# A change to a kernel

A Trainium2 kernel in raw Bass. Each change is traced through the code before it is run; then its result is given, and at the end why.

## The inputs

From the reference program:

~~~python
kernel_name = 'mk_vit_tower_d1_tok_img1024_r4_c116bf'
~~~

The reference program's inputs, by name, type and shape:

~~~text
x: float32 [64, 3, 64, 64]
L0_tok_W: float32 [256, 768]
L0_tok_b: float32 [256]
L0_tok_pos_emb: float32 [16, 256]
L0_attn_W_q: float32 [256, 256]
L0_attn_W_dkv: float32 [256, 64]
L0_attn_W_uk: float32 [64, 256]
L0_attn_W_uv: float32 [64, 256]
L0_attn_W_o: float32 [256, 256]
L0_attn_ln_gamma: float32 [64]
L0_attn_ln_beta: float32 [64]
L0_ffn_gate_w: float32 [8, 256]
L0_ffn_gate_bias: float32 [8]
L0_ffn_w1: float32 [8, 256, 256]
L0_ffn_w3: float32 [8, 256, 256]
L0_ffn_w2: float32 [8, 256, 256]
L0_ffn_sw1: float32 [512, 256]
L0_ffn_sw3: float32 [512, 256]
L0_ffn_sw2: float32 [256, 512]
~~~

## The kernel

This version passes the check below. Parts that the changes do not touch are left out, as marked.

~~~python
from contextlib import ExitStack
import numpy as np
import concourse.bass as bass
from concourse import mybir
F32 = mybir.dt.float32
I32 = mybir.dt.int32
ALU = mybir.AluOpType
ACT = mybir.ActivationFunctionType
AX = mybir.AxisListType
P = 128
IMAGES, CH, IMG, PS = 64, 3, 64, 16
NP = IMG // PS
T = NP * NP
D = 256
KD = D // P
FEAT = CH * PS * PS
KF = FEAT // P
HEADS, HD = 16, 16
HALF = 2
HPH = HEADS // HALF
LAT = 64
TOKENS = IMAGES * T
TILES = TOKENS // P
IPT = P // T
QG = 32
IPG = P // QG
GROUPS = IPT // IPG
E, INTER, TOPK = 8, 256, 2
KI = INTER // P
SINTER = 2 * INTER
KS = SINTER // P
SLOT_TILES = TOKENS * TOPK // P + E
EPS = 1e-5
RING = 4
BLOCKS = SLOT_TILES // RING
C_ID = 0
C_TRI = C_ID + P
C_ONE = C_TRI + P
C_CQ = C_ONE + P
C_SQ = C_CQ + HD
C_CK = C_SQ + HD
C_SK = C_CK + HD
C_CAUSAL = C_SK + HD
C_LT = C_CAUSAL + T
C_THR = C_LT + E * E
C_TILE = C_THR + E
C_MHALF = C_TILE + SLOT_TILES
C_HEAD = C_MHALF + 1
C_END = C_HEAD + HPH
R_POS = 0
R_B = R_POS + D
R_GAM = R_B + D
R_BET = R_GAM + LAT
R_BIAS = R_BET + LAT
R_END = R_BIAS + E
def bc(ap, n, at):
    pairs = [list(x) for x in ap.ap]
    shape = list(ap.shape)
    out = ap.unsqueeze(at)
    shape.insert(at, n)
    return out.broadcast_to(shape)
def tile(i, c):
    return 2 * i + c, c % 2, i + c // 2
def exists(g):
    return not isinstance(g, int) or 0 <= g < TILES
def later(n):
    return not isinstance(n, int) or n > 0
def stages(i, c):
    return {name: tile(i, c + ahead) for name, ahead in (("project", 3), ("spread", 2), ("attend", 1), ("close", 0))
            if exists(tile(i, c + ahead)[0])}
def slots(engine, slot):
    for c in range(-3, 1):
        slot(0, c)
    with engine.Fori(0, TILES // 2 - 2) as i:
        slot(i, 1)
        slot(i, 2)
    for c in range(TILES - 3, TILES):
        slot(0, c)
def build(nc, xp, w_emb, w_qd, w_kv, w_o, w_gs, w_s2, w_e13, w_e2, rows, consts, meta0, table0, out):
    ctx = ExitStack()
    with ctx:
        def sb(name, shape, dt=F32):
            return ctx.enter_context(nc.sbuf_tensor(name, shape, dt))
        def sem(name):
            return ctx.enter_context(nc.semaphore(name))
        bank = [ctx.enter_context(nc.psum_tensor(f"bank{i}", [P, 512], F32)) for i in range(8)]
        pj = [bank[0:2], bank[2:4]]
        at = [bank[4:6], bank[6:8]]
        xn_rows = nc.dram_tensor("xn_rows", (TOKENS, D), F32).ap()
        table = nc.dram_tensor("slot_table", (P * SLOT_TILES, 4), I32).ap()
        y_rows = nc.dram_tensor("y_rows", (TOKENS * TOPK + P * SLOT_TILES, D), F32).ap()
        wemb = sb("wemb", [P, KF, D])
# ... lines 93 to 99 left out
        cst = sb("cst", [P, C_END])
        row = sb("row", [P, R_END])
        ident = cst[:, C_ID:C_ID + P]
        xt = [sb(f"xt{u}", [P, KF, P]) for u in (0, 1)]
# ... lines 104 to 120 left out
        vx = [sb(f"vx{u}", [P, HALF * IPT, P]) for u in (0, 1)]
# ... lines 122 to 133 left out
        G = TILES * E
        rt = sb("rt", [P, 8, G])
        r5 = vx[1][:, 0:4, :].rearrange("p a b -> p (a b)")
        r6 = vx[1][:, 4:8, :].rearrange("p a b -> p (a b)")
        isk = sb("isk", [P, TOPK, G])
        sml = sb("sml", [P, 8, E])
# ... lines 140 to 147 left out
        def part(t, r, n):
            flat = t[:].rearrange("p a b c -> p (a b c)") if len(t.shape) == 4 else t[:].rearrange("p a b -> p (a b)")
            return flat[:, r * n:(r + 1) * n]
        xg = [part(vxT[0], r, D) for r in range(RING)]
        ye = [part(vxT[1], r, D) for r in range(RING)]
        xgT, et, eh, ehT = ([part(vx[0], 2 * n + r, D) for r in (0, 1)] for n in range(4))
        yg = [part(kx[r // 2], r % 2, 2 * TOPK * D).rearrange("p (g k d) -> p g k d", g=2, k=TOPK) for r in range(TILES // 2)]
        names = """ld_const ld_emb ld_qd ld_kv ld_o ld_s ld_e ld_init x_in0 x_in1 padded posb_ok
            emb h_ok h_stat h_aggr h_var h_rstd xn_ok xnT_ps xnT_ok qlat
            qc_ok qs_ok qr_ok l_stat l_aggr l_var l_rstd l_norm l_gam lat_ok latT_ps latT_ok qT_ps qT_ok
            k_ps kc_ok ks_ok kr_ok vT_ps vT_ok kT_ps kx_ok vx_ps vx_ok
            s_ps s_mask s_max s_sub s_exp s_sum s_rec pT_ps pT_ok pv_ps on_ok oT_ps oT_ok o_ps h2_ok
            h2_stat h2_aggr h2_var h2_rstd xn2_ok xn2T_ps xn2T_ok xn2T_kept xn2_free0 xn2_free1 g_ps lg_ok
            sh_ps sh_tanh sh_gate sh_ok hsT_ps hsT_ok z_ps acc_ok
            route d_max d_exp cnt_ps routed scattered tab_in et_ok
            gat0 gat1 gat2 gat3 xgT_ps xgT_ok eh_ps e_tanh e_gate eh_ok ehT_ps ehT_ok y_ps y_ok
            sct0 sct1 sct2 sct3 yg0 yg1 yg2 yg3 f_add f_ok out_a out_b""".split()
        s = {n: sem(n) for n in names}
        x_in = (s["x_in0"], s["x_in1"])
        xn2_free = (s["xn2_free0"], s["xn2_free1"])
        gat = [s[f"gat{r}"] for r in range(RING)]
        sct = [s[f"sct{r}"] for r in range(RING)]
        yg_in = [s[f"yg{r}"] for r in range(4)]
        PAIRS = TILES // 2
        steps_of = {"d": 0}
        block = ctx.enter_context(nc.Block())
        def heads(ap):
            return ap.rearrange("p (h j d) -> p h j d", h=HEADS, j=2)
        def by_head(ap):
            return ap.rearrange("p (h e) -> p h e", e=HD)
        @block.sync
        def _(sp):
            sp.dma_start(xt[0][:], xp[0]).then_inc(x_in[0], 16)
            sp.dma_start(cst[:], consts).then_inc(s["ld_const"], 16)
            sp.dma_start(row[:], rows).then_inc(s["ld_const"], 16)
            sp.dma_start(wqd[:], w_qd).then_inc(s["ld_qd"], 16)
            sp.dma_start(wkv[:], w_kv).then_inc(s["ld_kv"], 16)
            def patches(g):
                sp.wait_ge(s["emb"], g - 1)
                sp.dma_start(xt[g % 2][:], xp[g]).then_inc(x_in[g % 2], 16)
            patches(2)
            patches(3)
            sp.dma_start(wo[:], w_o).then_inc(s["ld_o"], 16)
            sp.dma_start(wgs[:], w_gs).then_inc(s["ld_s"], 16)
            sp.dma_start(ws2[:], w_s2).then_inc(s["ld_s"], 16)
            sp.dma_start(table, table0).then_inc(s["ld_init"], 16)
            sp.dma_start(meta[:], meta0).then_inc(s["ld_init"], 16)
            for g in range(TILES):
                if g + 4 < TILES:
                    patches(g + 4)
                sp.wait_ge(s["xn2_ok"], g + 1)
                sp.dma_start(xn_rows[g * P:(g + 1) * P, :], xn2[g % 2][:]).then_inc(xn2_free[g % 2], 16)
            sp.wait_ge(s["scattered"], 16 * TOPK * TILES)
            sp.dma_start(tb[:], table.rearrange("(p j) c -> p j c", p=P)).then_inc(s["tab_in"], 16)
            for r in range(RING):
                sp.wait_ge(sct[r], 16 * BLOCKS)
            y_tok = y_rows[0:TOKENS * TOPK, :].rearrange("(g p k) d -> p g k d", p=P, k=TOPK)
            for r in range(4):
                sp.dma_start(yg[r], y_tok[:, 2 * r:2 * r + 2]).then_inc(yg_in[r], 16)
            for g in range(0, TILES, 2):
                sp.wait_ge(s["f_ok"], g // 2 + 1)
                sp.dma_start(out[g * P:(g + 1) * P, :], acc[:, g, :]).then_inc(s["out_a"], 16)
            sp.wait_ge(s["out_a"], 16 * PAIRS)
            sp.wait_ge(s["out_b"], 16 * PAIRS)
        @block.gpsimd
        def _(pool):
            for u in (0, 1):
                nc.gpsimd.memset(qT[u][:, HALF * P:], 0.0).then_inc(s["padded"], 1)
                nc.gpsimd.memset(lat[u][:, LAT:], 0.0).then_inc(s["padded"], 1)
            for u in (0, 1):
                nc.gpsimd.memset(xn2[u][:, 0:1], 0.0).then_inc(xn2_free[u], 16)
            def rstd(u, g, src, tag):
                pool.wait_ge(s[tag + "_var"], g + 1)
                nc.gpsimd.tensor_tensor(st[u][:, src + 1:src + 2], st[u][:, src:src + 1], cst[:, C_MHALF:C_MHALF + 1],
                                        ALU.pow).then_inc(s[tag + "_rstd"], 1)
            def slot(i, c):
                now = stages(i, c)
                if "project" in now:
                    a, ua, _ = now["project"]
                    rstd(ua, a, 8, "h")
                if "close" in now:
                    o, uo, _ = now["close"]
                    rstd(uo, o, 32, "h2")
                if "project" in now:
                    rstd(ua, a, 20, "l")
            pool.wait_ge(s["ld_const"], 32)
            slots(pool, slot)
            pool.wait_ge(s["routed"], 1)
            pool.wait_ge(s["ld_init"], 32)
            for c in range(TOPK * TILES):
                nc.gpsimd.indirect_dma_start(
                    out=table, out_offset=bass.IndirectOffsetOnAxis(ap=ki[:, 3, c:c + 1], axis=0),
                    in_=meta[:, c, :], in_offset=None).then_inc(s["scattered"], 16)
            pool.wait_ge(s["tab_in"], 16)
            for u in (0, 1):
                pool.wait_ge(xn2_free[u], 16 * (1 + TILES // 2))
            def gather(j):
                nc.gpsimd.indirect_dma_start(
                    out=xg[j % RING], out_offset=None, in_=xn_rows,
                    in_offset=bass.IndirectOffsetOnAxis(ap=tb[:, j, 0:1], axis=0)).then_inc(gat[j % RING], 16)
            def scatter(j):
                pool.wait_ge(s["y_ok"], j + 1)
                nc.gpsimd.indirect_dma_start(
                    out=y_rows, out_offset=bass.IndirectOffsetOnAxis(ap=tb[:, j, 1:2], axis=0),
                    in_=ye[j % RING], in_offset=None).then_inc(sct[j % RING], 16)
            for j in range(RING):
                gather(j)
            for j in range(SLOT_TILES):
                if j + RING < SLOT_TILES:
                    pool.wait_ge(s["xgT_ps"], j + 1)
                    gather(j + RING)
                if j > 0:
                    scatter(j - 1)
            scatter(SLOT_TILES - 1)
        @block.scalar
        def _(act):
            act.dma_start(wemb[:], w_emb).then_inc(s["ld_emb"], 16)
            act.dma_start(xt[1][:], xp[1]).then_inc(x_in[1], 16)
            def copy(dst, src, ready, at, done):
                act.wait_ge(s[ready], at)
                nc.scalar.copy(dst, src).then_inc(s[done], 1)
            def v_blocks(u, g, hds):
                if hds[0] == 0:
                    act.wait_ge(s["padded"], 4)
                    act.wait_ge(s["vT_ps"], g + 1)
                for hd in hds:
                    m = nc.scalar.activation(vxT[u][:, :, hd, :], pj[u][0][:, 0:D].rearrange("p (a k) -> p a k", k=T),
                                             ACT.Copy, scale=cst[:, C_HEAD + hd:C_HEAD + hd + 1])
                if hds[-1] == HPH - 1:
                    m.then_inc(s["vT_ok"], 1)
            def vx_round(u, g, r):
                copy(vx[u][:, 4 * r:4 * r + 4, :].rearrange("p a b -> p (a b)"), pj[u][r % 2][:],
                     "vx_ps", 4 * g + r + 1, "vx_ok")
            def exp(u, g):
                act.wait_ge(s["s_sub"], g + 1)
                nc.scalar.activation(sc[u][:], sc[u][:], ACT.Exp).then_inc(s["s_exp"], 1)
            def pT_copy(u, g):
                copy(pT[u][:], at[u][1][:], "pT_ps", g + 1, "pT_ok")
            def oT_copy(u, g):
                copy(oT[u][:].rearrange("p (i q) -> p i q", q=T), at[u][1][:].rearrange("p (i q) -> p i q", q=QG)[:, :, 0:T],
                     "oT_ps", g + 1, "oT_ok")
            def slot(i, c):
                now = stages(i, c)
                if "spread" in now:
                    k, uk, _ = now["spread"]
                    copy(latT[uk][:], pj[uk][1][0:LAT, 0:P], "latT_ps", k + 1, "latT_ok")
                if "close" in now:
                    o, uo, _ = now["close"]
                    oT_copy(uo, o)
                if "spread" in now:
                    v_blocks(uk, k, (0, 1))
                if "project" in now:
                    a, ua, _ = now["project"]
                    copy(xnT[ua][:], pj[ua][1][:, 0:D], "xnT_ps", a + 1, "xnT_ok")
                if "spread" in now:
                    v_blocks(uk, k, (2, 3))
                if "attend" in now:
                    q, uq, _ = now["attend"]
                    exp(uq, q)
                if "spread" in now:
                    v_blocks(uk, k, (4, 5, 6, 7))
                if "attend" in now:
                    pT_copy(uq, q)
                if "spread" in now:
                    copy(qT[uk][:, 0:D], pj[uk][0][:, 0:D], "qT_ps", k + 1, "qT_ok")
                    vx_round(uk, k, 0)
                if "close" in now:
                    copy(gxT[uo][:], at[uo][1][:, 0:D], "xn2T_ps", o + 1, "xn2T_ok")
                if "spread" in now:
                    vx_round(uk, k, 1)
                if "close" in now:
                    nc.scalar.copy(xn2T[:, o, :], at[uo][1][:, 0:D]).then_inc(s["xn2T_kept"], 1)
                if "spread" in now:
                    vx_round(uk, k, 2)
                    vx_round(uk, k, 3)
            for e in range(E):
                act.dma_start(we13[:, e, :], w_e13[e]).then_inc(s["ld_e"], 16)
                act.dma_start(we2[:, e, :], w_e2[e]).then_inc(s["ld_e"], 16)
            slots(act, slot)
            def shared(g):
                u = g % 2
                act.wait_ge(s["sh_ps"], g + 1)
                nc.scalar.activation(th[u][:], bank[2 * u][:], ACT.Tanh, scale=0.5).then_inc(s["sh_tanh"], 1)
            def shared_T(g):
                copy(hsT[g % 2][:], bank[4 + g % 2][:], "hsT_ps", g + 1, "hsT_ok")
            act.wait_ge(s["d_max"], 1)
            nc.scalar.activation(rt[:, 0, :], rt[:, 0, :], ACT.Exp).then_inc(s["d_exp"], 1)
            shared(0)
# ... lines 336 to 338 left out
            shared_T(TILES - 1)
            def experts(it, first=False, last=False):
                for u in range(RING):
                    j, b = RING * it + u, u % 2
                    if first and u == 0:
                        copy(xgT[0], bank[0][:, 0:D], "xgT_ps", 1, "xgT_ok")
                        copy(xgT[1], bank[1][:, 0:D], "xgT_ps", 2, "xgT_ok")
                        tanh(0, 0)
                    if not (last and u == RING - 1):
                        tanh(j + 1, 1 - b)
                    if not (last and u >= RING - 2):
                        copy(xgT[b], bank[b][:, 0:D], "xgT_ps", j + 3, "xgT_ok")
                    copy(ehT[b], bank[4 + b][:, 0:INTER], "ehT_ps", j + 1, "ehT_ok")
                    if not (first and u == 0):
                        result(it, u - 1)
                if last:
                    result(it, RING - 1)
            def tanh(j, b):
                act.wait_ge(s["eh_ps"], j + 1)
                nc.scalar.activation(et[b], bank[2 + b][:, 0:INTER], ACT.Tanh, scale=0.5).then_inc(s["e_tanh"], 1)
            def result(it, u):
                j, b = RING * it + u, u % 2
                n = it if u >= 0 else it - 1
                if later(n):
                    act.wait_ge(sct[u % RING], 16 * n)
                copy(ye[u % RING], bank[6 + b][:, 0:D], "y_ps", j + 1, "y_ok")
            experts(0, first=True)
            experts(1)
            with act.Fori(2, BLOCKS - 1) as it:
                experts(it)
            experts(BLOCKS - 1, last=True)
            for g in range(1, TILES, 2):
                act.wait_ge(s["f_ok"], g // 2 + 1)
                act.dma_start(out[g * P:(g + 1) * P, :], acc[:, g, :]).then_inc(s["out_b"], 16)
        @block.vector
        def _(dve):
            dve.wait_ge(s["ld_const"], 32)
            nc.vector.tensor_tensor(posb[:], row[:, R_POS:R_POS + D], row[:, R_B:R_B + D], ALU.add).then_inc(s["posb_ok"], 1)
            def stats(u, g, src, col, ready, tag):
                dve.wait_ge(s["posb_ok"], 1)
                dve.wait_ge(s[ready], g + 1)
                nc.vector.bn_stats(st[u][:, col:col + 6], src).then_inc(s[tag + "_stat"], 1)
                dve.wait_ge(s["posb_ok"], 1)
                dve.wait_ge(s[tag + "_stat"], g + 1)
                nc.vector.bn_aggr(st[u][:, col + 6:col + 8], st[u][:, col:col + 6]).then_inc(s[tag + "_aggr"], 1)
                dve.wait_ge(s[tag + "_aggr"], g + 1)
                nc.vector.tensor_scalar(st[u][:, col + 8:col + 9], st[u][:, col + 7:col + 8], EPS, None,
                                        ALU.add).then_inc(s[tag + "_var"], 1)
            def normed(u, g, dst, src, col, tag, done):
                dve.wait_ge(s[tag + "_rstd"], g + 1)
                nc.vector.tensor_scalar(dst, src, st[u][:, col + 6:col + 7], st[u][:, col + 9:col + 10],
                                        ALU.subtract, ALU.mult).then_inc(s[done], 1)
            def embedded(u, g):
                dve.wait_ge(s["emb"], g + 1)
                nc.vector.tensor_tensor(acc[:, g, :], pj[u][0][:, 0:D], posb[:], ALU.add).then_inc(s["h_ok"], 1)
                stats(u, g, acc[:, g, :], 0, "h_ok", "h")
            def latent(u, g):
                normed(u, g, lat[u][:, 0:LAT], pj[u][0][:, D:D + LAT], 12, "l", "l_norm")
                dve.wait_ge(s["l_norm"], g + 1)
                nc.vector.tensor_tensor(latg[u][:], lat[u][:, 0:LAT], row[:, R_GAM:R_GAM + LAT], ALU.mult).then_inc(s["l_gam"], 1)
                dve.wait_ge(s["l_gam"], g + 1)
                nc.vector.tensor_tensor(lat[u][:, 0:LAT], latg[u][:], row[:, R_BET:R_BET + LAT], ALU.add).then_inc(s["lat_ok"], 1)
            def turn(u, ps, dst, col, ok):
                nc.vector.tensor_tensor(by_head(dst[u][:]), by_head(ps), bc(cst[:, col:col + HD], HEADS, 1),
                                        ALU.mult).then_inc(s[ok], 1)
            def turned(u, g, c, sn, r, tag):
                dve.wait_ge(s[tag + "s_ok"], g + 1)
                for j in (0, 1):
                    nc.vector.tensor_tensor(heads(r[u][:])[:, :, j, :], heads(c[u][:])[:, :, j, :],
                                            heads(sn[u][:])[:, :, 1 - j, :], ALU.add).then_inc(s[tag + "r_ok"], 1)
            def rope_q(u, g):
                turn(u, pj[u][0][:, 0:D], qc, C_CQ, "qc_ok")
                turn(u, pj[u][0][:, 0:D], qs, C_SQ, "qs_ok")
                turned(u, g, qc, qs, qr, "q")
            def k_blocks(u, g, hf):
                dve.wait_ge(s["kT_ps"], g + 1)
                kT = pj[u][1][:, hf * P:(hf + 1) * P].rearrange("p (i k) -> p i k", k=T)
                of = bc(bc(cst[:, C_HEAD:C_HEAD + HPH], T, 2), IPT, 1)
                nc.vector.tensor_tensor(kx[u][:, hf * IPT:(hf + 1) * IPT], bc(kT, HPH, 2), of, ALU.mult).then_inc(s["kx_ok"], 1)
            def masked(u, g):
                dve.wait_ge(s["s_ps"], g + 1)
                nc.vector.tensor_tensor(by_head(sc[u][:]), by_head(at[u][0][:]),
                                        bc(cst[:, C_CAUSAL:C_CAUSAL + T], GROUPS * HEADS, 1), ALU.add).then_inc(s["s_mask"], 1)
            def row_max(u, g):
                dve.wait_ge(s["s_mask"], g + 1)
                nc.vector.tensor_reduce(sx[u][:, 0, :], by_head(sc[u][:]), AX.X, ALU.max).then_inc(s["s_max"], 1)
            def less_max(u, g):
                dve.wait_ge(s["s_max"], g + 1)
                nc.vector.tensor_tensor(by_head(sc[u][:]), by_head(sc[u][:]), bc(sx[u][:, 0, :], T, 2),
                                        ALU.subtract).then_inc(s["s_sub"], 1)
            def row_sum(u, g):
                dve.wait_ge(s["s_exp"], g + 1)
                nc.vector.tensor_reduce(sx[u][:, 1, :], by_head(sc[u][:]), AX.X, ALU.add).then_inc(s["s_sum"], 1)
            def row_factor(u, g):
                dve.wait_ge(s["s_sum"], g + 1)
                nc.vector.reciprocal(sx[u][:, 2, :], sx[u][:, 1, :]).then_inc(s["s_rec"], 1)
            def attended(u, g):
                dve.wait_ge(s["s_rec"], g + 1)
                dve.wait_ge(s["pv_ps"], g + 1)
                nc.vector.tensor_tensor(by_head(on[u][:]), by_head(at[u][0][:]), bc(sx[u][:, 2, :], HD, 2), ALU.mult)\
                    .then_inc(s["on_ok"], 1)
            def residual(u, g):
                dve.wait_ge(s["o_ps"], g + 1)
                nc.vector.tensor_tensor(acc[:, g, :], at[u][0][:, 0:D], acc[:, g, :], ALU.add).then_inc(s["h2_ok"], 1)
            def norm2(u, g, n):
                dve.wait_ge(xn2_free[u], 16 * (n + 1))
                normed(u, g, xn2[u][:], acc[:, g, :], 24, "h2", "xn2_ok")
            def logits(u, g):
                dve.wait_ge(s["g_ps"], g + 1)
                nc.vector.tensor_copy(lg[:, g, :], at[u][0][:, 0:E]).then_inc(s["lg_ok"], 1)
            def slot(i, c):
                now = stages(i, c)
                if "close" in now:
                    o, uo, no = now["close"]
                    attended(uo, o)
                if "project" in now:
                    a, ua, _ = now["project"]
                    embedded(ua, a)
                if "attend" in now:
                    q, uq, _ = now["attend"]
                    masked(uq, q)
                if "project" in now:
                    normed(ua, a, xn[ua][:], acc[:, a, :], 0, "h", "xn_ok")
                if "attend" in now:
                    row_max(uq, q)
                if "spread" in now:
                    k, uk, _ = now["spread"]
                    dve.wait_ge(s["k_ps"], k + 1)
                    turn(uk, pj[uk][1][:, 0:D], kc, C_CK, "kc_ok")
                if "attend" in now:
                    less_max(uq, q)
                if "spread" in now:
                    turn(uk, pj[uk][1][:, 0:D], ks, C_SK, "ks_ok")
                if "close" in now:
                    residual(uo, o)
                if "spread" in now:
                    turned(uk, k, kc, ks, kr, "k")
                if "close" in now:
                    stats(uo, o, acc[:, o, :], 24, "h2_ok", "h2")
                if "project" in now:
                    stats(ua, a, pj[ua][0][:, D:D + LAT], 12, "qlat", "l")
                if "attend" in now:
                    row_sum(uq, q)
                if "spread" in now:
                    k_blocks(uk, k, 0)
                if "attend" in now:
                    row_factor(uq, q)
                if "close" in now:
                    norm2(uo, o, no)
                if "project" in now:
                    latent(ua, a)
                if "spread" in now:
                    k_blocks(uk, k, 1)
                if "project" in now:
                    rope_q(ua, a)
                if "close" in now:
                    logits(uo, o)
            dve.wait_ge(s["posb_ok"], 1)
            slots(dve, slot)
            def shared(g):
                u = g % 2
                dve.wait_ge(s["sh_tanh"], g + 1)
                nc.vector.scalar_tensor_tensor(hs[u][:], th[u][:], 1.0, bank[2 * u][:], ALU.add, ALU.mult).then_inc(s["sh_gate"], 1)
                dve.wait_ge(s["sh_gate"], g + 1)
                nc.vector.scalar_tensor_tensor(hs[u][:], hs[u][:], 0.5, bank[2 * u + 1][:], ALU.mult, ALU.mult).then_inc(s["sh_ok"], 1)
            def shared_add(g):
                dve.wait_ge(s["z_ps"], g + 1)
                nc.vector.tensor_tensor(acc[:, g, :], bank[6 + g % 2][:, 0:D], acc[:, g, :], ALU.add).then_inc(s["acc_ok"], 1)
            steps = [0]
            def step(ins):
                steps[0] += 1
                ins.then_inc(s["route"], 1)
                dve.wait_ge(s["route"], steps[0])
            def e3(ap):
                return ap.rearrange("p (g e) -> p g e", e=E)
            dve.wait_ge(s["lg_ok"], TILES)
            dd, pp, ss, rank, slot = (rt[:, n, :] for n in range(5))
            mx, sm, rs = (sml[:, n, :] for n in range(3))
# ... lines 517 to 560 left out
            for n, of in ((0, slot), (1, pp)):
                step(nc.vector.tensor_tensor(kkv, bc(of, TOPK, 1), isk[:], ALU.mult))
                step(nc.vector.tensor_reduce(kv[:, n, :], kk[:].rearrange("p (a e) -> p a e", e=E), AX.X, ALU.add))
            dve.wait_ge(s["ld_init"], 32)
            step(nc.vector.tensor_copy(meta[:].bitcast(F32)[:, :, 2], kv[:, 1, :]))
            step(nc.vector.tensor_copy(ki[:, 0, :], kv[:, 0, :]))
# ... lines 567 to 583 left out
            def experts(it):
                for u in range(RING):
                    j, b = RING * it + u, u % 2
                    hps = bank[2 + b]
                    dve.wait_ge(s["e_tanh"], j + 1)
                    nc.vector.scalar_tensor_tensor(eh[b], et[b], 1.0, hps[:, 0:INTER], ALU.add, ALU.mult).then_inc(s["e_gate"], 1)
                    dve.wait_ge(s["e_gate"], j + 1)
                    nc.vector.scalar_tensor_tensor(eh[b], eh[b], kk[:, bass.ds(j, 1)], hps[:, INTER:2 * INTER],
                                                   ALU.mult, ALU.mult).then_inc(s["eh_ok"], 1)
            with dve.Fori(0, BLOCKS) as it:
                experts(it)
            for r in range(TILES // 2):
# ... lines 596 to 600 left out
                nc.vector.tensor_tensor(a2, a2, sum2, ALU.add).then_inc(s["f_ok"], 1)
        @block.tensor
        def _(pe):
            def product(dst, pairs):
                for n, (a, b) in enumerate(pairs):
                    m = nc.tensor.matmul(dst, a, b, start=n == 0, stop=n == len(pairs) - 1)
                return m
            def transposed(dst, src, blocks, done):
                for b in range(blocks):
                    m = nc.tensor.transpose(dst[:, b * P:(b + 1) * P], src[:, b * P:(b + 1) * P], ident)
                m.then_inc(s[done], 1)
            def blocks_of(t, n):
                return [t[:, k * P:(k + 1) * P] for k in range(n)]
            def embed(u, g, n):
                pe.wait_ge(x_in[u], 16 * (n + 1))
                if later(n):
                    pe.wait_ge(s["vx_ok"], 4 * (g - 1))
                product(pj[u][0][:, 0:D], [(xt[u][:, k, :], wemb[:, k, :]) for k in range(KF)]).then_inc(s["emb"], 1)
            def xn_t(u, g):
                pe.wait_ge(s["xn_ok"], g + 1)
                transposed(pj[u][1], xn[u], KD, "xnT_ps")
            def q_latent(u, g):
                pe.wait_ge(s["xnT_ok"], g + 1)
                product(pj[u][0][:, 0:D + LAT], list(zip(blocks_of(xnT[u], KD), [wqd[:, k, :] for k in range(KD)])))\
                    .then_inc(s["qlat"], 1)
            def latent_t(u, g):
                pe.wait_ge(s["lat_ok"], g + 1)
                nc.tensor.transpose(pj[u][1][:, 0:P], lat[u][:], ident).then_inc(s["latT_ps"], 1)
            def keys(u, g):
                pe.wait_ge(s["latT_ok"], g + 1)
                product(pj[u][1][:, 0:D], [(latT[u][:], wkv[:, 0:D])]).then_inc(s["k_ps"], 1)
            def values_t(u, g):
                pe.wait_ge(s["qs_ok"], g + 1)
                for hf in range(HALF):
                    m = product(pj[u][0][:, hf * P:(hf + 1) * P], [(wkv[:, D + hf * P:D + (hf + 1) * P], latT[u][:])])
                m.then_inc(s["vT_ps"], 1)
            def k_t(u, g):
                pe.wait_ge(s["kr_ok"], 2 * (g + 1))
                transposed(pj[u][1], kr[u], HALF, "kT_ps")
            def q_t(u, g):
                pe.wait_ge(s["qr_ok"], 2 * (g + 1))
                pe.wait_ge(s["vT_ok"], g + 1)
                transposed(pj[u][0], qr[u], HALF, "qT_ps")
            def values(u, g, rounds):
                for r in rounds:
                    if r == 0:
                        pe.wait_ge(s["qT_ok"], g + 1)
                    elif r == 1:
                        pe.wait_ge(s["kx_ok"], 2 * (g + 1))
                    else:
                        pe.wait_ge(s["vx_ok"], 4 * g + r - 1)
                    for q in range(4):
                        m = nc.tensor.transpose(pj[u][r % 2][:, q * P:(q + 1) * P],
                                                vxT[u][:, 4 * r + q].rearrange("p h k -> p (h k)"), ident)
                    m.then_inc(s["vx_ps"], 1)
            def by_image(b, queries, blocks):
                for hf in range(HALF):
                    for gr in range(GROUPS):
                        c = (hf * GROUPS + gr) * P
                        for n in range(IPG):
                            im = gr * IPG + n
                            m = nc.tensor.matmul(b[n * QG:(n + 1) * QG, c:c + P], queries(hf, im), blocks(hf * IPT + im),
                                                 start=True, stop=True, tile_position=(0, n * QG))
                return m
            def scores(u, g, n):
                pe.wait_ge(s["kx_ok"], 2 * (g + 1))
                pe.wait_ge(s["qT_ok"], g + 1)
                if later(n):
                    pe.wait_ge(s["lg_ok"], g - 1)
                by_image(at[u][0], lambda hf, im: qT[u][:, hf * P + im * T:hf * P + im * T + QG],
                         lambda n: kx[u][:, n].rearrange("p h k -> p (h k)")).then_inc(s["s_ps"], 1)
            def exps_t(u, g):
                pe.wait_ge(s["s_exp"], g + 1)
                transposed(at[u][1], sc[u], GROUPS * HALF, "pT_ps")
            def attend(u, g):
                pe.wait_ge(s["pT_ok"], g + 1)
                pe.wait_ge(s["vx_ok"], 4 * g + 4)
                by_image(at[u][0], lambda hf, im: pT[u][:, hf * GROUPS * P + im * QG:hf * GROUPS * P + (im + 1) * QG],
                         lambda n: vx[u][:, n, :]).then_inc(s["pv_ps"], 1)
            def attended_t(u, g):
                pe.wait_ge(s["on_ok"], g + 1)
                transposed(at[u][1], on[u], GROUPS * HALF, "oT_ps")
            def o_proj(u, g):
                pe.wait_ge(s["oT_ok"], g + 1)
                product(at[u][0][:, 0:D], list(zip(blocks_of(oT[u], KD), [wo[:, k, :] for k in range(KD)]))).then_inc(s["o_ps"], 1)
            def xn2_t(u, g):
                pe.wait_ge(s["xn2_ok"], g + 1)
                transposed(at[u][1], xn2[u], KD, "xn2T_ps")
            def gate(u, g):
                pe.wait_ge(s["xn2T_ok"], g + 1)
                product(at[u][0][:, 0:P], list(zip(blocks_of(gxT[u], KD), [wgs[:, k, 0:P] for k in range(KD)]))).then_inc(s["g_ps"], 1)
            def slot(i, c):
                now = stages(i, c)
                if "project" in now:
                    a, ua, na = now["project"]
                    embed(ua, a, na)
                if "spread" in now:
                    k, uk, _ = now["spread"]
                    latent_t(uk, k)
                if "attend" in now:
                    q, uq, nq = now["attend"]
                    scores(uq, q, nq)
                if "spread" in now:
                    keys(uk, k)
                if "close" in now:
                    o, uo, _ = now["close"]
                    attended_t(uo, o)
                if "spread" in now:
                    values_t(uk, k)
                if "project" in now:
                    xn_t(ua, a)
                if "close" in now:
                    o_proj(uo, o)
                if "project" in now:
                    q_latent(ua, a)
                if "attend" in now:
                    exps_t(uq, q)
                if "spread" in now:
                    k_t(uk, k)
                if "attend" in now:
                    attend(uq, q)
                if "spread" in now:
                    q_t(uk, k)
                if "close" in now:
                    xn2_t(uo, o)
                if "spread" in now:
                    values(uk, k, (0, 1))
                if "close" in now:
                    gate(uo, o)
                if "spread" in now:
                    values(uk, k, (2, 3))
                if c == -2:
                    pe.wait_ge(s["ld_o"], 16)
                    pe.wait_ge(s["ld_s"], 32)
            pe.wait_ge(s["ld_const"], 32)
            pe.wait_ge(s["ld_emb"], 16)
            pe.wait_ge(s["ld_qd"], 16)
            pe.wait_ge(s["ld_kv"], 16)
            pe.wait_ge(s["padded"], 4)
            slots(pe, slot)
            def shared_up(g):
                u = g % 2
                if g >= 2:
                    pe.wait_ge(s["sh_ok"], g - 1)
                for n in (0, 1):
                    m = product(bank[2 * u + n][:], [(xn2T[:, g, k * P:(k + 1) * P], wgs[:, k, E + n * SINTER:E + (n + 1) * SINTER])
                                                     for k in range(KD)])
                m.then_inc(s["sh_ps"], 1)
            def shared_t(g):
                pe.wait_ge(s["sh_ok"], g + 1)
                if g >= 2:
                    pe.wait_ge(s["hsT_ok"], g - 1)
                transposed(bank[4 + g % 2], hs[g % 2], KS, "hsT_ps")
            def shared_down(g):
                pe.wait_ge(s["hsT_ok"], g + 1)
                if g >= 2:
                    pe.wait_ge(s["acc_ok"], g - 1)
                if g == 1:
                    pe.wait_ge(s["routed"], 1)
                product(bank[6 + g % 2][:, 0:D], [(hsT[g % 2][:, k * P:(k + 1) * P], ws2[:, k, :]) for k in range(KS)]).then_inc(s["z_ps"], 1)
            pe.wait_ge(s["lg_ok"], TILES)
            pe.wait_ge(s["xn2T_kept"], TILES)
            shared_up(0)
            shared_up(1)
            pe.wait_ge(s["route"], 13)
            product(bank[7][:, 0:G], [(cst[:, C_TRI:C_TRI + P], rt[:, 5, :])])
            product(bank[7][:, G:2 * G], [(cst[:, C_ONE:C_ONE + P], rt[:, 5, :])]).then_inc(s["cnt_ps"], 1)
            shared_t(0)
            for g in range(2, TILES):
# ... lines 770 to 774 left out
            shared_down(TILES - 1)
            pe.wait_ge(s["ld_e"], 32 * E)
            pe.wait_ge(s["et_ok"], 1)
            pe.wait_ge(s["acc_ok"], TILES)
            def gathered(it, u):
                j = RING * it + u
                pe.wait_ge(gat[u % RING], 16 * (it + 1 + u // RING))
                if u >= 2 or later(it):
                    pe.wait_ge(s["xgT_ok"], j - 1)
                transposed(bank[u % 2], xg[u % RING], KD, "xgT_ps")
            def expert(it, u):
                j = RING * it + u
                col = ti[0:1, j:j + 1] if isinstance(j, int) else ti[0:1, bass.ds(j, 1)]
                return pe.value_load(col, min_val=0, max_val=E - 1)
            def up(it, u):
                j, b = RING * it + u, u % 2
                w = we13[:, expert(it, u), :]
                pe.wait_ge(s["xgT_ok"], j + 1)
                product(bank[2 + b][:], [(xgT[b][:, k * P:(k + 1) * P], w[:, k * 2 * INTER:(k + 1) * 2 * INTER]) for k in range(KD)])\
                    .then_inc(s["eh_ps"], 1)
            def hidden(it, u):
                pe.wait_ge(s["eh_ok"], RING * it + u + 1)
                transposed(bank[4 + u % 2], eh[u % 2], KI, "ehT_ps")
            def down(it, u):
                j, b = RING * it + u, u % 2
                w = we2[:, expert(it, u), :]
                pe.wait_ge(s["ehT_ok"], j + 1)
                product(bank[6 + b][:, 0:D], [(ehT[b][:, k * P:(k + 1) * P], w[:, k * D:(k + 1) * D]) for k in range(KI)])\
                    .then_inc(s["y_ps"], 1)
            def experts(it, first=False, last=False):
                for u in range(RING):
                    if first and u == 0:
# ... lines 807 to 852 left out
def kernel(x, L0_tok_W, L0_tok_b, L0_tok_pos_emb, L0_attn_W_q, L0_attn_W_dkv, L0_attn_W_uk, L0_attn_W_uv, L0_attn_W_o,
# ... lines 854 to 858 left out
    def blocks(w, k):
        w = a(w)
        return np.ascontiguousarray(w.reshape(k, P, -1).transpose(1, 0, 2).reshape(P, -1))
    def spread(v):
        return np.broadcast_to(a(v)[None, :], (P, a(v).shape[0]))
    xs = a(x).reshape(TILES, IPT, CH, NP, PS, NP, PS).transpose(0, 2, 4, 6, 1, 3, 5).reshape(TILES, KF, P, P)
    c, meta, table = constants()
    ins = {
# ... lines 867 to 875 left out
        "rows": np.ascontiguousarray(np.concatenate(
            [np.tile(a(L0_tok_pos_emb), (IPT, 1)), spread(L0_tok_b), spread(L0_attn_ln_gamma), spread(L0_attn_ln_beta),
# ... lines 878 to 881 left out
    args = [nc.dram_tensor(n, v.shape, mybir.dt.from_np(v.dtype), kind="ExternalInput").ap() for n, v in ins.items()]
    args.append(nc.dram_tensor("out", (TOKENS, D), F32, kind="ExternalOutput").ap())
# ... lines 884 to 887 left out
~~~

## The check

Each version is built for the chip and then run in the instruction-level simulator with its race detector on. The run must end, and the outputs must be finite and agree with the reference within bounds. A version can fail by a data race, a semaphore race, a deadlock, NaN or inf, wrong values, a read of memory that it has not written, or a refusal by the build. The simulator fills memory that was never written with NaN and refuses most reads of bytes that still belong to an earlier tile.

## Change 1, to the kernel above

~~~diff
--- before.py
+++ after.py
@@ -152,7 +152,7 @@
         ye = [part(vxT[1], r, D) for r in range(RING)]
         xgT, et, eh, ehT = ([part(vx[0], 2 * n + r, D) for r in (0, 1)] for n in range(4))
         yg = [part(kx[r // 2], r % 2, 2 * TOPK * D).rearrange("p (g k d) -> p g k d", g=2, k=TOPK) for r in range(TILES // 2)]
-        names = """ld_const ld_emb ld_qd ld_kv ld_o ld_s ld_e ld_init x_in0 x_in1 padded posb_ok
+        names = """ld_const ld_row ld_emb0 ld_emb1 ld_qd ld_kv ld_o ld_s ld_e ld_init x_in0 x_in1 padded posb_ok
             emb h_ok h_stat h_aggr h_var h_rstd xn_ok xnT_ps xnT_ok qlat
             qc_ok qs_ok qr_ok l_stat l_aggr l_var l_rstd l_norm l_gam lat_ok latT_ps latT_ok qT_ps qT_ok
             k_ps kc_ok ks_ok kr_ok vT_ps vT_ok kT_ps kx_ok vx_ps vx_ok
@@ -173,13 +173,15 @@
         block = ctx.enter_context(nc.Block())
         def heads(ap):
             return ap.rearrange("p (h j d) -> p h j d", h=HEADS, j=2)
+        def vx_bank(u, r):
+            return (pj[u][0], at[u][1], at[u][0], at[u][1])[r]
         def by_head(ap):
             return ap.rearrange("p (h e) -> p h e", e=HD)
         @block.sync
         def _(sp):
             sp.dma_start(xt[0][:], xp[0]).then_inc(x_in[0], 16)
-            sp.dma_start(cst[:], consts).then_inc(s["ld_const"], 16)
-            sp.dma_start(row[:], rows).then_inc(s["ld_const"], 16)
+            sp.dma_start(wemb[:, KF // 2:], w_emb[:, KF // 2 * D:]).then_inc(s["ld_emb1"], 16)
+            sp.dma_start(row[:], rows).then_inc(s["ld_row"], 16)
             sp.dma_start(wqd[:], w_qd).then_inc(s["ld_qd"], 16)
             sp.dma_start(wkv[:], w_kv).then_inc(s["ld_kv"], 16)
             def patches(g):
@@ -230,7 +232,7 @@
                     rstd(uo, o, 32, "h2")
                 if "project" in now:
                     rstd(ua, a, 20, "l")
-            pool.wait_ge(s["ld_const"], 32)
+            pool.wait_ge(s["ld_const"], 16)
             slots(pool, slot)
             pool.wait_ge(s["routed"], 1)
             pool.wait_ge(s["ld_init"], 32)
@@ -261,7 +263,8 @@
             scatter(SLOT_TILES - 1)
         @block.scalar
         def _(act):
-            act.dma_start(wemb[:], w_emb).then_inc(s["ld_emb"], 16)
+            act.dma_start(wemb[:, 0:KF // 2], w_emb[:, 0:KF // 2 * D]).then_inc(s["ld_emb0"], 16)
+            act.dma_start(cst[:], consts).then_inc(s["ld_const"], 16)
             act.dma_start(xt[1][:], xp[1]).then_inc(x_in[1], 16)
             def copy(dst, src, ready, at, done):
                 act.wait_ge(s[ready], at)
@@ -276,7 +279,7 @@
                 if hds[-1] == HPH - 1:
                     m.then_inc(s["vT_ok"], 1)
             def vx_round(u, g, r):
-                copy(vx[u][:, 4 * r:4 * r + 4, :].rearrange("p a b -> p (a b)"), pj[u][r % 2][:],
+                copy(vx[u][:, 4 * r:4 * r + 4, :].rearrange("p a b -> p (a b)"), vx_bank(u, r)[:],
                      "vx_ps", 4 * g + r + 1, "vx_ok")
             def exp(u, g):
                 act.wait_ge(s["s_sub"], g + 1)
@@ -288,9 +291,15 @@
                      "oT_ps", g + 1, "oT_ok")
             def slot(i, c):
                 now = stages(i, c)
+                if "attend" in now:
+                    q, uq, _ = now["attend"]
+                    vx_round(uq, q, 1)
+                    vx_round(uq, q, 2)
                 if "spread" in now:
                     k, uk, _ = now["spread"]
                     copy(latT[uk][:], pj[uk][1][0:LAT, 0:P], "latT_ps", k + 1, "latT_ok")
+                if "attend" in now:
+                    vx_round(uq, q, 3)
                 if "close" in now:
                     o, uo, _ = now["close"]
                     oT_copy(uo, o)
@@ -302,7 +311,6 @@
                 if "spread" in now:
                     v_blocks(uk, k, (2, 3))
                 if "attend" in now:
-                    q, uq, _ = now["attend"]
                     exp(uq, q)
                 if "spread" in now:
                     v_blocks(uk, k, (4, 5, 6, 7))
@@ -313,13 +321,7 @@
                     vx_round(uk, k, 0)
                 if "close" in now:
                     copy(gxT[uo][:], at[uo][1][:, 0:D], "xn2T_ps", o + 1, "xn2T_ok")
-                if "spread" in now:
-                    vx_round(uk, k, 1)
-                if "close" in now:
                     nc.scalar.copy(xn2T[:, o, :], at[uo][1][:, 0:D]).then_inc(s["xn2T_kept"], 1)
-                if "spread" in now:
-                    vx_round(uk, k, 2)
-                    vx_round(uk, k, 3)
             for e in range(E):
                 act.dma_start(we13[:, e, :], w_e13[e]).then_inc(s["ld_e"], 16)
                 act.dma_start(we2[:, e, :], w_e2[e]).then_inc(s["ld_e"], 16)
@@ -372,7 +374,8 @@
                 act.dma_start(out[g * P:(g + 1) * P, :], acc[:, g, :]).then_inc(s["out_b"], 16)
         @block.vector
         def _(dve):
-            dve.wait_ge(s["ld_const"], 32)
+            dve.wait_ge(s["ld_const"], 16)
+            dve.wait_ge(s["ld_row"], 16)
             nc.vector.tensor_tensor(posb[:], row[:, R_POS:R_POS + D], row[:, R_B:R_B + D], ALU.add).then_inc(s["posb_ok"], 1)
             def stats(u, g, src, col, ready, tag):
                 dve.wait_ge(s["posb_ok"], 1)
@@ -451,6 +454,9 @@
                 if "close" in now:
                     o, uo, no = now["close"]
                     attended(uo, o)
+                if "spread" in now:
+                    k, uk, _ = now["spread"]
+                    rope_q(uk, k)
                 if "project" in now:
                     a, ua, _ = now["project"]
                     embedded(ua, a)
@@ -462,7 +468,6 @@
                 if "attend" in now:
                     row_max(uq, q)
                 if "spread" in now:
-                    k, uk, _ = now["spread"]
                     dve.wait_ge(s["k_ps"], k + 1)
                     turn(uk, pj[uk][1][:, 0:D], kc, C_CK, "kc_ok")
                 if "attend" in now:
@@ -489,8 +494,6 @@
                     latent(ua, a)
                 if "spread" in now:
                     k_blocks(uk, k, 1)
-                if "project" in now:
-                    rope_q(ua, a)
                 if "close" in now:
                     logits(uo, o)
             dve.wait_ge(s["posb_ok"], 1)
@@ -611,13 +614,24 @@
                 m.then_inc(s[done], 1)
             def blocks_of(t, n):
                 return [t[:, k * P:(k + 1) * P] for k in range(n)]
-            def embed(u, g, n):
+            def embed(u, g, n, first):
                 pe.wait_ge(x_in[u], 16 * (n + 1))
                 if later(n):
-                    pe.wait_ge(s["vx_ok"], 4 * (g - 1))
-                product(pj[u][0][:, 0:D], [(xt[u][:, k, :], wemb[:, k, :]) for k in range(KF)]).then_inc(s["emb"], 1)
-            def xn_t(u, g):
+                    pe.wait_ge(s["vx_ok"], 4 * g - 7)
+                for k in range(KF):
+                    if first and k == KF // 2:
+                        pe.wait_ge(s["ld_emb1"], 16)
+                    m = nc.tensor.matmul(pj[u][0][:, 0:D], xt[u][:, k, :], wemb[:, k, :], start=k == 0, stop=k == KF - 1)
+                m.then_inc(s["emb"], 1)
+                if first:
+                    pe.wait_ge(s["ld_const"], 16)
+                    pe.wait_ge(s["ld_qd"], 16)
+                    pe.wait_ge(s["ld_kv"], 16)
+                    pe.wait_ge(s["padded"], 4)
+            def xn_t(u, g, n):
                 pe.wait_ge(s["xn_ok"], g + 1)
+                if later(n):
+                    pe.wait_ge(s["kx_ok"], 2 * g - 2)
                 transposed(pj[u][1], xn[u], KD, "xnT_ps")
             def q_latent(u, g):
                 pe.wait_ge(s["xnT_ok"], g + 1)
@@ -641,16 +655,18 @@
                 pe.wait_ge(s["qr_ok"], 2 * (g + 1))
                 pe.wait_ge(s["vT_ok"], g + 1)
                 transposed(pj[u][0], qr[u], HALF, "qT_ps")
-            def values(u, g, rounds):
+            def values(u, g, n, rounds):
                 for r in rounds:
                     if r == 0:
                         pe.wait_ge(s["qT_ok"], g + 1)
-                    elif r == 1:
-                        pe.wait_ge(s["kx_ok"], 2 * (g + 1))
-                    else:
-                        pe.wait_ge(s["vx_ok"], 4 * g + r - 1)
+                    elif r == 1 and later(n):
+                        pe.wait_ge(s["xn2T_kept"], g - 1)
+                    elif r == 2 and later(n):
+                        pe.wait_ge(s["lg_ok"], g - 1)
+                    elif r == 3:
+                        pe.wait_ge(s["vx_ok"], 4 * g + 2)
                     for q in range(4):
-                        m = nc.tensor.transpose(pj[u][r % 2][:, q * P:(q + 1) * P],
+                        m = nc.tensor.transpose(vx_bank(u, r)[:, q * P:(q + 1) * P],
                                                 vxT[u][:, 4 * r + q].rearrange("p h k -> p (h k)"), ident)
                     m.then_inc(s["vx_ps"], 1)
             def by_image(b, queries, blocks):
@@ -662,19 +678,18 @@
                             m = nc.tensor.matmul(b[n * QG:(n + 1) * QG, c:c + P], queries(hf, im), blocks(hf * IPT + im),
                                                  start=True, stop=True, tile_position=(0, n * QG))
                 return m
-            def scores(u, g, n):
+            def scores(u, g):
                 pe.wait_ge(s["kx_ok"], 2 * (g + 1))
                 pe.wait_ge(s["qT_ok"], g + 1)
-                if later(n):
-                    pe.wait_ge(s["lg_ok"], g - 1)
+                pe.wait_ge(s["vx_ok"], 4 * g + 3)
                 by_image(at[u][0], lambda hf, im: qT[u][:, hf * P + im * T:hf * P + im * T + QG],
                          lambda n: kx[u][:, n].rearrange("p h k -> p (h k)")).then_inc(s["s_ps"], 1)
             def exps_t(u, g):
                 pe.wait_ge(s["s_exp"], g + 1)
+                pe.wait_ge(s["vx_ok"], 4 * g + 4)
                 transposed(at[u][1], sc[u], GROUPS * HALF, "pT_ps")
             def attend(u, g):
                 pe.wait_ge(s["pT_ok"], g + 1)
-                pe.wait_ge(s["vx_ok"], 4 * g + 4)
                 by_image(at[u][0], lambda hf, im: pT[u][:, hf * GROUPS * P + im * QG:hf * GROUPS * P + (im + 1) * QG],
                          lambda n: vx[u][:, n, :]).then_inc(s["pv_ps"], 1)
             def attended_t(u, g):
@@ -693,13 +708,16 @@
                 now = stages(i, c)
                 if "project" in now:
                     a, ua, na = now["project"]
-                    embed(ua, a, na)
-                if "spread" in now:
-                    k, uk, _ = now["spread"]
+                    embed(ua, a, na, c == -3)
+                if "attend" in now:
+                    q, uq, nq = now["attend"]
+                    values(uq, q, nq, (1, 2))
+                if "spread" in now:
+                    k, uk, nk = now["spread"]
                     latent_t(uk, k)
                 if "attend" in now:
-                    q, uq, nq = now["attend"]
-                    scores(uq, q, nq)
+                    scores(uq, q)
+                    values(uq, q, nq, (3,))
                 if "spread" in now:
                     keys(uk, k)
                 if "close" in now:
@@ -708,7 +726,7 @@
                 if "spread" in now:
                     values_t(uk, k)
                 if "project" in now:
-                    xn_t(ua, a)
+                    xn_t(ua, a, na)
                 if "close" in now:
                     o_proj(uo, o)
                 if "project" in now:
@@ -724,19 +742,13 @@
                 if "close" in now:
                     xn2_t(uo, o)
                 if "spread" in now:
-                    values(uk, k, (0, 1))
+                    values(uk, k, nk, (0,))
                 if "close" in now:
                     gate(uo, o)
-                if "spread" in now:
-                    values(uk, k, (2, 3))
                 if c == -2:
                     pe.wait_ge(s["ld_o"], 16)
                     pe.wait_ge(s["ld_s"], 32)
-            pe.wait_ge(s["ld_const"], 32)
-            pe.wait_ge(s["ld_emb"], 16)
-            pe.wait_ge(s["ld_qd"], 16)
-            pe.wait_ge(s["ld_kv"], 16)
-            pe.wait_ge(s["padded"], 4)
+            pe.wait_ge(s["ld_emb0"], 16)
             slots(pe, slot)
             def shared_up(g):
                 u = g % 2
~~~

### Trace

1. The diff, in order.
 - Names: `ld_emb` becomes `ld_emb0`/`ld_emb1`, and `ld_row` is new.
 - `vx_bank(u, r)`: pj[u][0], at[u][1], at[u][0], at[u][1] for rounds 0 to 3.
 - sync: loads the second half of `wemb`, then `row` on `ld_row`.
 - gpsimd: `ld_const` waited at 16.
 - scalar: first half of `wemb`, then `cst`. `vx_round` reads `vx_bank`; rounds 1, 2, 3 move to the attend stage of the next slot.
 - vector: waits `ld_const` 16 and `ld_row` 16; `rope_q` moves from project to spread.
 - tensor: `embed` waits `4 * g - 7` and holds the start-up waits; `xn_t` waits `kx_ok`; `values` is split (0), (1, 2), (3); `scores` loses `lg_ok` and gains `vx_ok` 4g+3; `exps_t` gains `vx_ok` 4g+4, which leaves `attend`; the prologue waits only `ld_emb0`.

2. Loads. KF = 768/128 = 6, so the halves are 3 blocks. `wemb[:, 3:]` is [P,3,256], 768 elements per partition, and `w_emb[:, 768:]` holds the same 768, since `blocks` gives [P, KF*D]. The whole load already paired a 3-D tile with a 2-D source. The two ranges are disjoint, each with its own semaphore. `embed` at c = -3 waits `ld_emb1` 16 before k = 3, and `ld_emb0` before k = 0. Later embeds follow on the same queue.

3. Who reads `cst` and `row`? Vector waits for both. Gpsimd reads only `C_MHALF` and waits `ld_const` 16, now a single DMA's full count. Tensor uses `ident` first in `xn_t`, after the waits at the end of the first `embed`. Scalar reads `C_HEAD` after `vT_ps`, which follows tensor's wait. `wqd`, `wkv` and `padded` are waited before `q_latent`, `keys` and `latent_t`. No printed line still uses `ld_emb`; the left-out lines are unseen.

4. Counting `vx_ok`. On scalar, tile k gets round 0 in its spread slot and rounds 1, 2, 3 in the following slot, before round 0 of k+1. Tile 0 takes values 1 (c = -2), then 2, 3, 4 (c = -1); then tile 1 round 0 gives 5. On tensor, `vx_ps` follows the same order: (0,) late in one slot, (1, 2) then (3,) early in the next. `4 * g + r + 1` stays exact, with one incrementing engine each.

5. Bank pj[u][0] for `embed`. The last user is tile g-2, round 0, copied at `vx_ok` = 4(g-2)+1 = 4g-7. For g = 2 that is 1; for g = 4 (i = 0, c = 1) it is 9, tile 2's round 0; for g = 7 it is 21, tile 5's. Tiles 0 and 1 have n = 0 and skip it. The earlier qT copy is covered by `qT_ok` ahead of round 0.

6. Bank pj[u][1] for `xn_t`. Rounds 1 and 3 no longer use it, so its last reader is `k_blocks(g-2)`, both halves. `kx_ok` reaches 2(g-1) = 2g-2 after them, exactly the new wait. For g = 2 it asks 2. The old round-1 wait on `kx_ok` guarded the same bank and has no purpose for at[u][1].

7. Banks at[u][1] and at[u][0] for rounds 1 and 2 of tile q. Could the closing of q-2 still be read there? The at[u][1] readers are the gxT copy and then the xn2T copy; `xn2T_kept` >= q-1 means tiles 0 to q-2 are kept. at[u][0] was last read by `logits(q-2)`, closed by `lg_ok` >= q-1. At q = 2 both ask 1; q = 7 asks 6; q = 0 and 1 have no earlier user. The tile closing in the same slot is q-1, of the other parity.

8. Reuse inside tile q. Round 3 overwrites round 1's bank after `vx_ok` 4q+2. `scores` overwrites round 2's bank after 4q+3. `exps_t` overwrites round 3's after 4q+4. The `lg_ok` wait removed from `scores` now stands before round 2, earlier on the same queue. `attend` needs all four vx rounds, and `exps_t` waited for them earlier. The Trainium skill's PSUM page wants bank sharing guarded by semaphores per bank; each handover here has one.

9. SBUF operands over longer lives. Rounds 1 to 3 read `vxT[u]` one slot later. `v_blocks(k)` rewrites it for tile k after scalar's round-3 copy of k-2, one slot earlier, so its transpose had finished. Round 1 needs `vT_ok`, waited in `q_t`. `vx[u]` round 0 for k is written after `oT_copy(k-2)`, whose `oT_ps` follows `on_ok` and hence `pv_ps(k-2)`.

10. `rope_q` moved. It reads pj[uk][0] columns 0:256, written by `q_latent(k)` in the previous slot; `qlat` was waited by vector's latent stats there. Could tensor overwrite first? `latent_t` and `keys` write pj[uk][1]; `values_t` waits `qs_ok`; `embed` of that slot has the other parity. The latent column reads are closed by `lat_ok` before `latent_t`. For `qr[u]`, the old reader `q_t(k-2)` precedes the qT copy and round 0, which `embed(k)` waited for, and vector waited `emb` for k. That chain also covers the qc and qs reads.

11. Is there a cycle? Middle slot, closing o, q = o+1, k = o+2, a = o+3. Tensor: of scalar and vector work, embed and rounds 1, 2 need only the previous slot's. Scalar copies rounds 1, 2, releasing `scores`; `latent_t` is issued before `scores`, so the latT copy can run. Round 3 follows `scores`, then scalar's round-3 copy. `keys` has latT. `attended_t` needs `attended`, first on vector. `values_t` needs `rope_q`, second on vector. `xn_t` needs `embedded`, `masked` (`s_ps` issued) and the pool's rstd. `o_proj` needs `oT_copy`, which stands before the v_blocks.

12. Rest of that slot: `q_latent` needs the xnT copy; `exps_t` needs exp, behind `k_ps` (issued); `k_t` needs `residual`, whose `o_ps` is issued; `attend` needs pT_copy. `q_t` has `qr_ok` and `vT_ok`; `xn2_t` needs `norm2`, behind `kT_ps` and `qlat`, both issued. Round 0 needs the qT copy, and `gate` needs the gxT copy, behind round 0's copy, which tensor issued first. No cycle.

13. Ends. At c = -3 only project runs; c = -2 adds spread of 0; c = -1 attends 0 and embeds 2 with `vx_ok` >= 1, from c = -2. The start-up waits need only DMAs and four memsets. At c = 6 the last attend is tile 7, doing rounds 1 to 3; c = 7 closes it. `uq`, `uk` and `k` are bound before each use. Afterwards banks 0 to 7 are taken after `lg_ok` 8 and `xn2T_kept` 8; tile 7's copies precede its close on scalar, so routing in vx[1] and the shared phase find them free.

14. Weighing. No data, semaphore or bank fault was found. The riskiest new access is round 1 writing at[u][1] where tile q-2's xn2T was just read; `pe.wait_ge(s["xn2T_kept"], g - 1)` closes it. Residual risk lies in the sliced DMA operands and unseen lines. The forecast is a pass.

Verdict before the run: it passes the check (chance of passing: 90 in 100).

### Result

The version passed the check.

## Why change 1 passed

A near version deadlocked:

~~~text
DeadlockException: Deadlock detected!
simulate(): machine quiescent with 50 timeline(s) still parked — deadlock:
  core 0 I-128: parked on SemWait { wait: SyncWait { sync_type: semaphore, id: 118, ant_name: Some("h_var"), wait_mode: sem_ge_imm, wait_value: Some(3), wait_reg: None }, receive_overhead_ns: 35 }
  core 0 I-1631: parked on SemWait { wait: SyncWait { sync_type: semaphore, id: 147, ant_name: Some("vx_ok"), wait_mode: sem_ge_imm, wait_value: Some(4), wait_reg: None }, receive_overhead_ns: 29 }
[cut]
~~~

From that version to this one (the hunks that bear on the fault; 5 others are left out):

~~~diff
--- before.py
+++ after.py
@@ -174,4 +174,6 @@
         def heads(ap):
             return ap.rearrange("p (h j d) -> p h j d", h=HEADS, j=2)
+        def vx_bank(u, r):
+            return (pj[u][0], at[u][1], at[u][0], at[u][1])[r]
         def by_head(ap):
             return ap.rearrange("p (h e) -> p h e", e=HD)
@@ -278,5 +280,5 @@
                     m.then_inc(s["vT_ok"], 1)
             def vx_round(u, g, r):
-                copy(vx[u][:, 4 * r:4 * r + 4, :].rearrange("p a b -> p (a b)"), pj[u][r % 2][:],
+                copy(vx[u][:, 4 * r:4 * r + 4, :].rearrange("p a b -> p (a b)"), vx_bank(u, r)[:],
                      "vx_ps", 4 * g + r + 1, "vx_ok")
             def exp(u, g):
@@ -616,5 +618,5 @@
                 pe.wait_ge(x_in[u], 16 * (n + 1))
                 if later(n):
-                    pe.wait_ge(s["vx_ok"], 4 * (g - 1))
+                    pe.wait_ge(s["vx_ok"], 4 * g - 7)
                 for k in range(KF):
                     if first and k == KF // 2:
@@ -652,14 +656,16 @@
                 pe.wait_ge(s["vT_ok"], g + 1)
                 transposed(pj[u][0], qr[u], HALF, "qT_ps")
-            def values(u, g, rounds):
+            def values(u, g, n, rounds):
                 for r in rounds:
                     if r == 0:
                         pe.wait_ge(s["qT_ok"], g + 1)
-                    elif r == 1:
-                        pe.wait_ge(s["kx_ok"], 2 * (g + 1))
-                    else:
-                        pe.wait_ge(s["vx_ok"], 4 * g + r - 1)
+                    elif r == 1 and later(n):
+                        pe.wait_ge(s["xn2T_kept"], g - 1)
+                    elif r == 2 and later(n):
+                        pe.wait_ge(s["lg_ok"], g - 1)
+                    elif r == 3:
+                        pe.wait_ge(s["vx_ok"], 4 * g + 2)
                     for q in range(4):
-                        m = nc.tensor.transpose(pj[u][r % 2][:, q * P:(q + 1) * P],
+                        m = nc.tensor.transpose(vx_bank(u, r)[:, q * P:(q + 1) * P],
                                                 vxT[u][:, 4 * r + q].rearrange("p h k -> p (h k)"), ident)
                     m.then_inc(s["vx_ps"], 1)
~~~

The change is easiest to break at the `vx_ok` wait in `embed`, the first step of a slot on tensor. In slot c = -1, tensor runs `embed(2)` before `values(uq, q, nq, (1, 2))` of tile 0. At that point only tile 0's round 0 is certain, so `vx_ok` can count on 1. `pe.wait_ge(s["vx_ok"], 4 * g - 7)` asks 1 for g = 2, 9 for g = 4 and 21 for g = 7: always round 0 of g-2.

The near version had already moved rounds 1 to 3 behind `embed`, but kept `pe.wait_ge(s["vx_ok"], 4 * (g - 1))`. For g = 2 that asks 4, whose last three increments need transposes standing later on the same queue. The message shows `vx_ok` parked at 4 and `h_var` at 3. The latter is the pool waiting for tile 2's statistics.

A lower count alone would have freed pj too early. `vx_bank` puts rounds 1 to 3 in the `at` banks, so round 0 is the only vx round left in pj[u][0]. `kx_ok` at `2 * g - 2` covers pj[u][1]. `xn2T_kept` and `lg_ok` at g-1 cover the borrowed banks. The deciding rule, that a queue cannot pass a wait fed by its own later instructions, follows from the code and the message.

The trace in hindsight. The forecast was right. Step 5 decided it, with steps 4 and 11: tile 0's round 0 gives `vx_ok` 1, and g = 2 asks 1, available from slot c = -2. Steps 6 to 8 recount correctly: 2g-2 = 2 at g = 2, q-1 = 6 at q = 7, and 4q+2, 4q+3 and 4q+4 inside a tile. The result settles the doubt about sliced DMA operands and the lines left out, including step 3's remark on `ld_emb`, as far as the build and the simulator go; a chip run is not run.

To carry over. When work that feeds a counter is moved into a later pipeline slot, recompute every wait on that counter that now stands ahead of it on the same queue, beginning with the first tile that waits. Before lowering such a count, check that the postponed work has left the bank which the wait protected.
